# Modulated causal attention, then six window-attention layers with gated feed-forward

A Trainium2 kernel in raw Bass, and a series of changes to it. Each change is traced through the code, then its result is given.

The kernel has three parts that share `resT`: part A computes modulated causal attention over 8 sequences, part B runs six layers of window attention with a gated feed-forward, and part C scales and adds the result to the saved tokens. Part B is one software pipeline over `STEPS`, with 192 tiles of 128 tokens, in which each engine has its own instruction stream and different stages work on different tiles or sequences in one step. The vector engine sums the squares of the q and k heads into `sums`, the pool engine turns them into inverse norms in `rnorm` and scales `rc`, and the tensor engine transposes and multiplies. The sync engine loads weights, with one chunk of the next layer's projection passing through `w_raw` per sequence. Within a part, semaphores with running counts order the engines, and the memsets at the top of the pool block signal on `zeroed`.

## The inputs

The reference program's inputs, by name, type and shape:

~~~text
L0_attn_x: float32 [8, 512, 128]
L0_attn_Wq: float32 [128, 128]
L0_attn_Wk: float32 [128, 128]
L0_attn_Wv: float32 [128, 128]
L0_attn_Wo: float32 [128, 128]
L0_ffn_Wqkv: float32 [6, 128, 3072]
L0_ffn_q_scale: float32 [6, 64]
L0_ffn_k_scale: float32 [6, 64]
L0_ffn_Wo: float32 [6, 1024, 128]
L0_ffn_ln_g: float32 [6, 128]
L0_ffn_ln_b: float32 [6, 128]
L0_ffn_W1: float32 [6, 128, 682]
L0_ffn_b1: float32 [6, 682]
L0_ffn_W2: float32 [6, 341, 128]
L0_ffn_b2: float32 [6, 128]
L0_c: float32 [8, 128]
L0_wmod: float32 [128, 768]
~~~

## The kernel

This version passes the check below. Parts that the changes do not touch are left out, as marked.

~~~python
import concourse.bass as bass
from concourse import mybir
from contextlib import ExitStack
import math
import numpy as np
BATCH, TOKENS, DIM = 8, 512, 128
P = 128
TILES = TOKENS // P
A_HEADS = 16
A_HDIM = DIM // A_HEADS
DEPTH, HEADS, HDIM, WINDOW = 6, 16, 64, 32
INNER = HEADS * HDIM
FF = int(DIM * 4 * 2 / 3)
PAIRS = HEADS // 2
KEYS = 2 * WINDOW
QKV = 3 * INNER
WCHUNK = QKV // BATCH
NSEQ = DEPTH * BATCH
NT = NSEQ * TILES
MASKED = -1e30
FFC = [(0, 128), (128, 128), (256, FF - 256)]
VECS = 9
# ... lines 23 to 60 left out
class AttnTally:
    AHEAD = ["h", "q", "qr", "k", "kr"] + [f"g{i}" for i in range(6)]
    def __init__(self, steady, keep=lambda e: True):
        self.steady = [e for e in steady if keep(e)]
    def events(self, b):
        if not isinstance(b, int):
            return self.steady
        return [e for e in self.steady if (e in self.AHEAD and b < BATCH - 1) or (e[-1] == "'" and b > 0)
                or (e not in self.AHEAD and e[-1] != "'" and 0 <= b < BATCH)]
    def start(self, b):
        if isinstance(b, int):
            return sum(len(self.events(k)) for k in range(-1, b))
        return len(self.events(-1)) + len(self.events(0)) + (b - 1) * len(self.steady)
    def at(self, b, name):
        return self.start(b) + self.events(b).index(name) + 1
A_FILLS = ["g6", "g7", "v", "y'", "yt'", "h2'"] + AttnTally.AHEAD
A_BY_VECTOR = ("q", "qr", "k", "kr", "yt'")
A_FILL = AttnTally(A_FILLS)
A_ACT = AttnTally(A_FILLS, lambda e: e not in A_BY_VECTOR)
A_DVE = AttnTally(A_FILLS, lambda e: e in A_BY_VECTOR)
LAST_STEP = NT + 5
# ... lines 82 to 91 left out
RING = {fill: i for i, fill in enumerate(ring_order())}
def program(nc, t_in, out):
    f32, f32r, bf16 = mybir.dt.float32, mybir.dt.float32r, mybir.dt.bfloat16
    ALU, ACT, AX = mybir.AluOpType, mybir.ActivationFunctionType, mybir.AxisListType
    def need(eng, sem, value):
        if not isinstance(value, int) or value > 0:
            eng.wait_ge(sem, value)
    ctx = ExitStack()
    with ctx:
        def alloc(stack):
            return (lambda n, s, d=f32: stack.enter_context(nc.sbuf_tensor(n, s, d)),
                    lambda n, s, d=f32: stack.enter_context(nc.psum_tensor(n, s, d)),
                    lambda n: stack.enter_context(nc.semaphore(n)))
# ... lines 105 to 113 left out
        x_attended = nc.dram_tensor("x_attended", (P, BATCH * TILES, DIM), f32, kind="Internal").ap()
# ... lines 115 to 117 left out
CUBIC = math.sqrt(0.375)
RSQRT_PARTS = 2
RSQRT_STEPS = 1 + 4 + 3
def rsqrt(nc, dve, x, y, t, sem, base):
    first_guess(nc, x, y, sem)
    cubic(nc, dve, x, y, t, sem, base)
    newton(nc, dve, x, y, t, sem, base)
    dve.wait_ge(sem, base + RSQRT_STEPS)
def first_guess(nc, x, y, sem):
    i32, ALU = mybir.dt.int32, mybir.AluOpType
    nc.vector.tensor_scalar(y.bitcast(i32), x.bitcast(i32), -0.5, float(0x5F3759DF), ALU.mult, ALU.add).then_inc(sem, 1)
def cubic(nc, dve, x, y, t, sem, base):
    ALU = mybir.AluOpType
# ... lines 131 to 138 left out
def newton(nc, dve, x, y, t, sem, base):
    ALU = mybir.AluOpType
# ... lines 141 to 146 left out
def part_a(nc, t_in, alloc, need, x_attended, resT, ident, masks, causal_mask, ident_bf, mod, vecs):
    f32, f32r, bf16 = mybir.dt.float32, mybir.dt.float32r, mybir.dt.bfloat16
    ALU, ACT, AX = mybir.AluOpType, mybir.ActivationFunctionType, mybir.AxisListType
    ctx = ExitStack()
    with ctx:
        sb, ps, sem = alloc(ctx)
        LAG = 12
        RING = LAG // 4 + 1
# ... lines 155 to 206 left out
        NU, NQ = len(units), len(units) // 4
        by_act = [i % 2 == 0 for i in range(NU)]
        STEPS = NU + LAG + 4
# ... lines 210 to 216 left out
        def norms_before(b, ahead):
            if isinstance(b, int) and b in (-1, BATCH):
                return 0 if b < 0 else 2 * BATCH - 1
            return 2 * b + ahead
        def gbank(name):
            return gen[A_FILLS.index(name) % 2]
        def gfree(b, name):
            return (g_dve, A_DVE.at(b, name)) if name in A_BY_VECTOR else (g_act, A_ACT.at(b, name))
        def gfree_before(b, name):
            events = A_FILL.events(b)
            for e in reversed(events[:events.index(name)]):
                if gbank(e) is gbank(name):
                    return gfree(b, e)
            return g_act, A_ACT.start(b)
        xv = t_in["L0_attn_x"].rearrange("b (t p) d -> p (b t) d", p=P)
        @block.sync
        def _(sp):
            sp.dma_start(c_row[:, :], t_in["L0_c"]).then_inc(loaded, 16)
            for i, w in enumerate(("Wq", "Wk", "Wv", "Wo")):
                sp.dma_start(w_raw[:, i, :], t_in["L0_attn_" + w]).then_inc(loaded, 16)
            sp.dma_start(ident[:, :], t_in["ident"]).then_inc(loaded, 16)
            sp.dma_start(masks[:, :], t_in["masks"]).then_inc(loaded, 16)
            sp.dma_start(wmod[:, :, :], t_in["L0_wmod"].rearrange("k (m f) -> k m f", m=6)).then_inc(loaded, 16)
            sp.dma_start(rows[:, 0:P], t_in["L0_ffn_ln_g"]).then_inc(loaded, 16)
            sp.dma_start(rows[:, P:2 * P], t_in["L0_ffn_ln_b"]).then_inc(loaded, 16)
            sp.dma_start(rows[:, 2 * P:3 * P], t_in["L0_ffn_b2"]).then_inc(loaded, 16)
            sp.dma_start(rows[:, 3 * P:], t_in["L0_ffn_b1"]).then_inc(loaded, 16)
            sp.dma_start(rope[:, :, :], t_in["a_rope"]).then_inc(loaded, 16)
            sp.dma_start(sel_raw[:, :, :], t_in["a_sel"].rearrange("p g s f -> p (g s) f")).then_inc(loaded, 16)
            sp.dma_start(xtok[:, :, :], xv).then_inc(x_in, 16)
            with nc.sync.Fori(1, BATCH) as b:
                sp.wait_ge(g_dve, A_DVE.at(b, "yt'"))
                tiles = bass.ds((b - 1) * TILES, TILES)
                sp.dma_start(x_attended[:, tiles, :], xtok[:, tiles, :]).then_inc(kept, 16)
            sp.wait_ge(g_dve, A_DVE.at(BATCH, "yt'"))
            tiles = slice((BATCH - 1) * TILES, BATCH * TILES)
            sp.dma_start(x_attended[:, tiles, :], xtok[:, tiles, :]).then_inc(kept, 16)
            sp.wait_ge(kept, 16 * BATCH)
        NLOAD = 14 * 16
# ... lines 256 to 258 left out
        def _(pe):
# ... lines 260 to 282 left out
            def body(b, cur, prev, nxt):
                def fill(name, body):
                    need(pe, *gfree_before(b, name))
                    body(gbank(name)).then_inc(g_fill, 1)
                def transposes4(src):
                    def body(bank):
                        for j in range(TILES):
                            last = nc.tensor.transpose(bank[:, j * P:(j + 1) * P], src(j), ident[:, :])
                        return last
                    return body
                def project(w, src):
                    return lambda bank: nc.tensor.matmul(bank[:, :], w, src, start=True, stop=True)
# ... lines 295 to 320 left out
                def turn(i):
# ... lines 322 to 324 left out
                    if i >= 2:
                        pe.wait_ge(t_act if by_act[i] else t_dve, b * (NU // 2) + i // 2)
                    for k in range(j + 1):
                        last = nc.tensor.transpose(pt[i % 2][:, k * P:(k + 1) * P],
# ... lines 329 to 346 left out
                def output(bank):
                    for g in range(4):
                        last = nc.tensor.matmul(bank[:, :], wo_rows[:, g, :], oT[:, g, :], start=(g == 0), stop=(g == 3))
                    return last
# ... lines 351 to 397 left out
                def out(name, *args, **kw):
                    act.wait_ge(g_fill, A_FILL.at(b, name))
                    nc.scalar.activation(*args, **kw).then_inc(g_act, 1)
                def stack_out(name):
                    g, c = divmod(int(name[1:]), 2)
                    out(name, qkG[:, c, g, :], gbank(name)[:, :], ACT.Copy)
# ... lines 404 to 410 left out
                def group_out(g):
                    act.wait_ge(o_full, b * NQ + 4 * g + 4)
                    nc.scalar.activation(oT[:, g, :], po[:, :], ACT.Copy).then_inc(o_act, 1)
# ... lines 414 to 452 left out
        @block.gpsimd
        def _(pool):
            nc.gpsimd.memset(values[:, :, :, :], 0.0).then_inc(val_z, 1)
            with nc.gpsimd.Fori(0, BATCH) as b:
                for u in range(NQ):
                    w = (u % 4 + 1) * P
                    pool.wait_ge(rd_d, b * NQ + u + 1)
                    pr = prob[:, u % RING, :, 0:w]
                    nc.gpsimd.tensor_tensor(pr, pr, rden[:, u % 2, :].rearrange("p (h o) -> p h o", o=1)
                                            .broadcast_to([P, 4, w]), ALU.mult).then_inc(scaled, 1)
        @block.vector
        def _(dve):
# ... lines 465 to 479 left out
            gates = mod[:, 2:6:3, :]
            nc.vector.tensor_scalar(both, both, 1.0, None, ALU.add).then_inc(mod_d, 1)
            nc.vector.tensor_scalar(sgn[:, :, :], gates, 0.0, 2.0, ALU.is_ge, ALU.mult).then_inc(mod_d, 1)
            dve.wait_ge(mod_d, 2)
            nc.vector.tensor_scalar(sgn[:, :, :], sgn[:, :, :], -1.0, None, ALU.add).then_inc(mod_d, 1)
            dve.wait_ge(mod_d, 3)
            nc.vector.tensor_tensor(gates, gates, sgn[:, :, :], ALU.mult).then_inc(mod_d, 1)
            dve.wait_ge(mod_d, 4)
            nc.vector.scalar_tensor_tensor(gates, gates, 0.25, sgn[:, :, :], ALU.max, ALU.mult).then_inc(mod_d, 1)
            dve.wait_ge(mod_d, 5)
            dve.wait_ge(x_in, 16)
            def body(b, cur, prev, nxt):
                def norm(seq, ahead, part):
# ... lines 493 to 497 left out
                    if part == 1:
# ... lines 499 to 503 left out
                        nc.vector.tensor_scalar(var[:, :].rearrange("p (t o) -> p t o", o=1), mv[:, :, 1:2], 1e-5, None,
                                                ALU.add).then_inc(st, 1)
                        dve.wait_ge(st, base + 9)
                        first_guess(nc, var[:, :], rstd[:, :], rstd_d)
# ... lines 508 to 511 left out
                    if part == 2 + RSQRT_PARTS:
                        dve.wait_ge(rstd_d, root + RSQRT_STEPS)
                        for j in range(TILES):
                            nc.vector.tensor_scalar(xn[:, j:j + 1, :], xtok[:, bass.ds(seq * TILES + j, 1), :], mv[:, j, 0:1],
# ... lines 516 to 522 left out
                for i in range(NU + LAG + 1):
# ... lines 524 to 526 left out
                    if prev and i == 10:
                        dve.wait_ge(g_fill, A_FILL.at(b, "yt'"))
                        xb = xtok[:, bass.ds((b - 1) * TILES, TILES), :]
                        nc.vector.tensor_tensor(xb, gbank("yt'")[:, :].rearrange("p (t f) -> p t f", t=TILES), xb,
                                                ALU.add).then_inc(g_dve, 1)
                        dve.wait_ge(*gfree(b, "yt'"))
                        dve.sem_inc(passed, 1)
# ... lines 534 to 542 left out
                    if nxt and 28 <= i < 32:
# ... lines 544 to 547 left out
                        if r:
                            dve.wait_ge(*gfree(b, name))
                            nc.vector.tensor_tensor(rot1[:, c, :], rot1[:, c, :], rot2[:, c, :], ALU.add).then_inc(rope_a, 1)
                    if nxt and i in (31, 33):
                        c = (i - 31) // 2
# ... lines 553 to 569 left out
def part_b(nc, t_in, alloc, need, resT, ident, win_mask, ident_bf, vecs):
    f32, f32r, bf16 = mybir.dt.float32, mybir.dt.float32r, mybir.dt.bfloat16
    ALU, ACT, AX = mybir.AluOpType, mybir.ActivationFunctionType, mybir.AxisListType
    ctx = ExitStack()
    with ctx:
# ... lines 575 to 582 left out
        rope0 = sb("rope0", [P, 2, TILES, 2, HDIM])
        rope = sb("rope_b", [P, 2, TILES, 2, HDIM])
        qks = sb("qks", [P, 2, HDIM])
        mean_w = sb("mean_w", [P, P])
        xa_hi = sb("xa_hi", [P, WINDOW + TOKENS], f32r)
        xa_lo = sb("xa_lo", [P, WINDOW + TOKENS], f32r)
        squares = sb("squares", [P, 2, INNER])
        sums = sb("sums", [P, 2 * HEADS + TILES])
        rnorm = sb("rnorm", [P, 2, 2 * HEADS + TILES])
        minus_half = sb("minus_half", [P, 2 * HEADS + TILES])
        rc = sb("rc", [P, 2, 2, INNER])
        rs = sb("rs", [P, 2, INNER])
        qT = sb("qT", [P, PAIRS, P])
        kT = sb("kT", [P, PAIRS, WINDOW + TOKENS])
        prob = [sb(f"prob_b{i}", [P, PAIRS, 2, KEYS]) for i in range(2)]
        rmax = sb("rmax", [P, 2, PAIRS])
        rsum = sb("rsum", [P, PAIRS, 2])
        rinv = sb("rinv", [P, PAIRS, 2])
        pT = sb("pT", [P, PAIRS, P])
# ... lines 602 to 612 left out
        scr = ps("scr", [P, 2, PAIRS, KEYS])
        qks_in = sem("qks_in"); consts_in = sem("consts_in"); raw_in = sem("raw_in"); wo_in = sem("wo_in")
        w1_in = sem("w1_in"); w2_in = sem("w2_in"); moved = sem("moved")
        zeroed = sem("zeroed"); pe_passed = sem("pe_passed"); sp_passed = sem("sp_passed"); act_passed = sem("act_passed")
        w_hi_done = sem("w_hi_done"); w_lo_done = sem("w_lo_done")
        x_hi_done = sem("x_hi_done"); x_lo_done = sem("x_lo_done")
        rope_done = sem("rope_done"); vec_done = sem("vec_done")
        proj_full = sem("proj_full"); sq_done = sem("sq_done"); ss_done = sem("ss_done")
        straight_done = sem("straight_done"); turned_done = sem("turned_done"); add_done = sem("add_done")
        clamp_done = sem("clamp_done"); rn_done = sem("rn_done"); unit_done = sem("unit_done")
        ring_full = sem("ring_full"); ring_free = sem("ring_free")
        scr_full = sem("scr_full"); max_done = sem("max_done"); sub_done = sem("sub_done")
        exp_done = sem("exp_done"); sum_done = sem("sum_done"); inv_done = sem("inv_done"); prob_done = sem("prob_done")
        attn_full = sem("attn_full"); attn_added = sem("attn_added"); xs_done = sem("xs_done")
        mean_full = sem("mean_full"); centred = sem("centred"); xq_done = sem("xq_done")
        var_full = sem("var_full"); var_read = sem("var_read"); spread_done = sem("spread_done")
        spread_full = sem("spread_full"); normed = sem("normed"); h_done = sem("h_done")
        gelu_full = sem("gelu_full"); lin_full = sem("lin_full"); gelu_done = sem("gelu_done"); gated = sem("gated")
        down_full = sem("down_full"); ffn_read = sem("ffn_read"); res_done = sem("res_done")
# ... lines 632 to 637 left out
        HALVES = [slice(0, half_tokens), slice(half_tokens, TOKENS)]
        STEPS = range(-3, LAST_STEP + 1)
        def tile(k):
            return 0 <= k < NT
        def seq_at(g, lag):
            n, r = divmod(g - lag, TILES)
            return n if r == 0 and 0 <= n < NSEQ else None
        def starts_layer(n):
            return n is not None and n % BATCH == 0
        def ring_bank(name, k):
            return ring[RING[name, k] % 2]
        def proj_bank(c, k):
            return proj[c][:, k * 512:(k + 1) * 512]
        @block.sync
        def _(sp):
            sp.dma_start(rope0[:, :, :, :, :], t_in["b_rope"]).then_inc(consts_in, 16)
            def load_qks(layer):
                for c, name in enumerate(("L0_ffn_q_scale", "L0_ffn_k_scale")):
                    sp.dma_start(qks[:, c, :], t_in[name][layer:layer + 1, :].broadcast_to([P, HDIM])).then_inc(qks_in, 16)
            def load_wo(layer):
                sp.dma_start(wo[:, :, :], t_in["L0_ffn_Wo"][layer, :, :].rearrange("(c p) f -> p c f", p=P)).then_inc(wo_in, 16)
            def load_w1(layer):
                sp.dma_start(w1[:, :], t_in["L0_ffn_W1"][layer, :, :]).then_inc(w1_in, 16)
            def load_w2(layer):
                w2v = t_in["L0_ffn_W2"]
                sp.dma_start(w2[:, 0:2, :], w2v[layer, 0:2 * P, :].rearrange("(c p) f -> p c f", p=P)).then_inc(w2_in, 16)
                sp.dma_start(w2[0:FF - 2 * P, 2, :], w2v[layer, 2 * P:FF, :]).then_inc(w2_in, 16)
            def load_chunk(i):
                layer, s = divmod(i, BATCH)
                sp.dma_start(w_raw[:, :], wqkv[layer, :, s * WCHUNK:(s + 1) * WCHUNK]).then_inc(raw_in, 16)
            load_qks(0)
            for s in range(BATCH):
                chunk = slice(s * WCHUNK, (s + 1) * WCHUNK)
                sp.dma_start(first_raw[:, chunk], wqkv[0, :, chunk]).then_inc(raw_in, 16)
            load_wo(0)
            load_w1(0)
            load_w2(0)
            sp.wait_ge(w_lo_done, BATCH)
            load_chunk(BATCH)
            for k in range(NT):
                n, j = divmod(k, TILES)
                sp.wait_ge(ring_free, RING["V1", k] + 1)
                sp.sem_inc(sp_passed, 1)
                if k:
                    sp.wait_ge(ring_full, RING["O1", k - 1] + 1)
                own, before = vown[:, k % 2, :, :, :], vown[:, 1 - k % 2, :, :, :]
                for dst, b, rows, src, s in ((64, 0, 64, own[0:64], 1), (0, 0, 64, own[64:P], 1),
                                             (32, 1, 96, own[0:96], 0), (0, 1, 32, before[96:P], 0),
                                             (0, 2, 64, own[32:96], 1), (96, 2, 32, own[0:32], 1),
                                             (64, 2, 32, before[96:P], 1)):
                    sp.dma_start(vmoved[dst:dst + rows, b, :, :], src[:, s, :, :]).then_inc(moved, 16)
                if j == 1 and n + BATCH + 1 < NSEQ:
                    sp.wait_ge(w_lo_done, BATCH + n + 1)
                    load_chunk(BATCH + n + 1)
                if j == 1 and n and n % BATCH == 0:
                    sp.wait_ge(attn_full, 2 * n)
                    load_wo(n // BATCH)
                if j == 1 and n > 1 and n % BATCH == 1:
                    sp.wait_ge(lin_full, 3 * (n - 1))
                    load_w1(n // BATCH)
                if j == 2 and n > 1 and n % BATCH == 1:
                    sp.wait_ge(down_full, n - 1)
                    load_w2(n // BATCH)
                if j == 2 and n % BATCH == 0 and n + BATCH < NSEQ:
                    sp.wait_ge(rope_done, 6 * (n // BATCH) + 6)
                    load_qks(n // BATCH + 1)
        @block.tensor
        def _(pe):
            pe.wait_ge(zeroed, 7)
            def begin(name, k):
                i = RING[name, k]
                need(pe, ring_free, i - 1)
                return ring[i % 2]
            def proj_emptied(c, k):
                u = 2 * min(k, NT - 1) + c + 1
                pe.wait_ge(turned_done, u)
                pe.wait_ge(sq_done, u)
            def split_product(bank, x_cols, w_cols):
                nc.tensor.matmul(bank, xa_hi[:, x_cols], w_cols(w_hi), start=True, stop=False)
                nc.tensor.matmul(bank, xa_hi[:, x_cols], w_cols(w_lo), start=False, stop=False)
                return nc.tensor.matmul(bank, xa_lo[:, x_cols], w_cols(w_hi), start=False, stop=True)
            def project(c, k):
                q, j = divmod(k, TILES)
                if c == 0 and j == 0:
                    pe.wait_ge(x_lo_done, 4 * q + 2)
                    pe.wait_ge(w_lo_done, BATCH * (q // BATCH + 1))
                if c == 0 and j == 2:
                    pe.wait_ge(x_lo_done, 4 * q + 4)
# ... lines 726 to 737 left out
                def cols(w):
                    return w[:, par, 2 * INNER:3 * INNER].rearrange("p (q h d) -> p q h d", h=2, d=HDIM)[:, :, b, :]
                split_product(bank[:, :], slice(WINDOW + j * P, WINDOW + (j + 1) * P), cols).then_inc(ring_full, 1)
            def transpose_qk(k, i):
                half, c = divmod(i, 2)
                if half == 0:
                    pe.wait_ge(unit_done, 2 * k + c + 1)
                bank = begin(f"T{i}", k)
                for p in range(4):
                    o = (4 * half + p) * P
                    last = nc.tensor.transpose(bank[:, p * P:(p + 1) * P], rc[:, k % 2, c, o:o + P], ident[:, :])
                last.then_inc(ring_full, 1)
# ... lines 750 to 807 left out
            def mean(n, g):
                pe.wait_ge(xs_done, 2 * n + 2)
                proj_emptied(1, g + 1)
                nc.tensor.matmul(proj_bank(1, 1), mean_w[:, :], xs[:, :], start=True, stop=True).then_inc(mean_full, 1)
            def variance(n, g):
                pe.wait_ge(xq_done, n + 1)
                proj_emptied(0, g + 1)
                for i in range(TILES):
                    last = nc.tensor.matmul(proj_bank(0, 1)[:, i:i + 1], xq[:, i * P:(i + 1) * P], mean_w[:, 0:1],
                                            start=True, stop=True)
                last.then_inc(var_full, 1)
            def spread(n, g):
                pe.wait_ge(spread_done, n + 1)
                proj_emptied(1, g + 1)
                for i in range(TILES):
                    last = nc.tensor.transpose(proj_bank(1, 1)[:, i * P:(i + 1) * P], dev[:, i, :], ident[:, :])
                last.then_inc(spread_full, 1)
            def feed_up(bank, i):
                o, w = FFC[i % 3]
                o += FF if i < 3 else 0
                return nc.tensor.matmul(bank[0:w, :], w1[:, o:o + w], xc[:, :], start=True, stop=True)
# ... lines 829 to 836 left out
            for g in STEPS:
# ... lines 838 to 842 left out
                if up is not None:
                    pe.wait_ge(w1_in, 16 * (up // BATCH + 1))
                    pe.wait_ge(h_done, up + 1)
                    feed_up(begin("up", up), 0).then_inc(ring_full, 1)
                if tile(g + 1):
                    if j == 0 and rest is not None:
# ... lines 849 to 854 left out
                    if j == 3 and up is not None:
                        pe.wait_ge(normed, up + 1)
                    if j == 3 and seq_at(g, 3) is not None:
                        pe.wait_ge(attn_added, 2 * seq_at(g, 3) + 1)
                    project(1, g + 1)
                if up is not None:
                    proj_emptied(0, g + 1)
                    feed_up(proj_bank(0, 0), 3).then_inc(lin_full, 1)
                if tile(g):
                    values(g, 0)
                    values(g, 1)
                if rest is not None:
                    pe.wait_ge(gelu_done, 3 * rest + 2)
                    proj_emptied(0, g + 1)
                    feed_up(proj_bank(0, 0), 5).then_inc(lin_full, 1)
                if seq_at(g, 9) is not None:
                    feed_down(seq_at(g, 9), g)
                if seq_at(g, 6) is not None:
                    variance(seq_at(g, 6), g)
                if up is not None:
                    pe.wait_ge(gated, 3 * up + 1)
                    feed_up(proj_bank(0, 0), 1).then_inc(gelu_full, 1)
                if tile(g):
                    transpose_qk(g, 3)
# ... lines 879 to 886 left out
                if up is not None:
                    proj_emptied(1, g + 1)
                    feed_up(proj_bank(1, 0), 2).then_inc(gelu_full, 1)
                if tile(g - 1):
                    weigh(g - 1)
                if seq_at(g, 5) is not None:
                    mean(seq_at(g, 5), g)
                if up is not None:
                    feed_up(proj_bank(1, 1), 4).then_inc(lin_full, 1)
                if tile(g + 2):
                    if j == 0 and rest is not None:
# ... lines 898 to 900 left out
                    if j == 2 and seq_at(g, 6) is not None:
                        pe.wait_ge(var_read, seq_at(g, 6) + 1)
                    if j == 3 and up is not None:
                        pe.wait_ge(gelu_done, 3 * up + 2)
                    project(0, g + 2)
                if seq_at(g, 4) is not None:
                    output(seq_at(g, 4), 1, g)
                if seq_at(g, 6) is not None:
                    spread(seq_at(g, 6), g)
                if seq_at(g, 2) is not None:
                    output(seq_at(g, 2), 0, g)
                if tile(g + 1):
                    transpose_qk(g + 1, 0)
                    transpose_qk(g + 1, 1)
        @block.scalar
        def _(act):
            act.wait_ge(zeroed, 7)
            def stage_hi(n, half):
                if n >= BATCH:
                    act.wait_ge(res_done, n - BATCH + 1)
                for rows, col, tok, width in stage[half]:
                    nc.scalar.activation(xa_hi[rows, col:col + width], resT[rows, n % BATCH, tok:tok + width],
                                         ACT.Copy).then_inc(x_hi_done, 1)
            def split_hi(i, src):
                layer, s = divmod(i, BATCH)
                nc.scalar.activation(w_hi[:, layer % 2, s * WCHUNK:(s + 1) * WCHUNK], src, ACT.Copy).then_inc(w_hi_done, 1)
            def empty(name, k, dst, src):
                act.wait_ge(ring_full, RING[name, k] + 1)
                nc.scalar.activation(dst, src, ACT.Copy).then_inc(ring_free, 1)
            def by_pair(name, k, q):
                return ring_bank(name, k)[:, :].rearrange("p (q k) -> p q k", q=q)
# ... lines 932 to 943 left out
            def values_out(k, b):
                if b == 0:
                    need(act, moved, k * 7 * 16)
                empty(f"V{b}", k, vown[:, k % 2, b, :, :], by_pair(f"V{b}", k, PAIRS))
            def probs_out(k, i):
                empty(f"P{i}", k, pT[:, 4 * i:4 * i + 4, :], by_pair(f"P{i}", k, 4))
# ... lines 950 to 954 left out
            def gelu(n, i, src, ready, count):
                w = FFC[i][1]
                act.wait_ge(ready, count)
                return nc.scalar.activation(hid[0:w, i, :], src[0:w, :], ACT.Gelu, bias=vec[0:w, 6 + i:7 + i])
# ... lines 959 to 961 left out
            for g in STEPS:
# ... lines 963 to 967 left out
                if up is not None:
                    gelu(up, 0, ring_bank("up", up), ring_full, RING["up", up] + 1).then_inc(ring_free, 1)
                    act.wait_ge(ring_free, RING["up", up] + 1)
                    act.sem_inc(gelu_done, 1)
                if tile(g + 1):
# ... lines 973 to 986 left out
                if seq_at(g, 9) is not None:
                    n = seq_at(g, 9)
                    act.wait_ge(down_full, n + 1)
                    nc.scalar.activation(xc[:, :], proj_bank(0, 1), ACT.Identity, bias=vec[:, 2:3]).then_inc(ffn_read, 1)
                if tile(g - 1):
                    probs_out(g - 1, 0)
                if up is not None:
                    gelu(up, 1, proj_bank(0, 0), gelu_full, 2 * up + 1).then_inc(gelu_done, 1)
                if g % TILES == 3 and BATCH <= (g + 1) // TILES + BATCH < NSEQ:
                    i = (g + 1) // TILES + BATCH
# ... lines 997 to 1002 left out
                if up is not None:
                    gelu(up, 2, proj_bank(1, 0), gelu_full, 2 * up + 2).then_inc(gelu_done, 1)
                if tile(g - 1):
                    attention_out(g - 1, 0)
# ... lines 1007 to 1024 left out
                    qk_out(g + 1, 1)
        @block.gpsimd
        def _(pool):
            nc.gpsimd.memset(xa_hi[:, 0:WINDOW + 1].bitcast(f32), 0.0).then_inc(zeroed, 1)
            nc.gpsimd.memset(xa_lo[:, 0:WINDOW + 1].bitcast(f32), 0.0).then_inc(zeroed, 1)
            nc.gpsimd.memset(kT[:, :, 0:WINDOW], 0.0).then_inc(zeroed, 1)
            nc.gpsimd.memset(xs[:, 0:1], 0.0).then_inc(zeroed, 1)
            nc.gpsimd.memset(mean_w[:, :], 1.0 / DIM).then_inc(zeroed, 1)
            nc.gpsimd.memset(vown[:, 1, :, :, :], 0.0).then_inc(zeroed, 1)
            nc.gpsimd.memset(minus_half[:, :], -0.5).then_inc(zeroed, 1)
            pool.wait_ge(consts_in, 16)
            def split_lo(i, src):
                layer, s = divmod(i, BATCH)
                chunk = slice(s * WCHUNK, (s + 1) * WCHUNK)
                pool.wait_ge(w_hi_done, i + 1)
                nc.gpsimd.tensor_tensor(w_lo[:, layer % 2, chunk], src, w_hi[:, layer % 2, chunk].bitcast(f32),
                                        ALU.subtract).then_inc(w_lo_done, 1)
            def load_vec(layer):
                nc.gpsimd.tensor_copy(vec[:, :], vecs[:, :, layer]).then_inc(vec_done, 1)
            def stage_lo(n, half):
                count = 4 * n + 2 * half
                for i, (rows, col, tok, width) in enumerate(stage[half]):
                    pool.wait_ge(x_hi_done, count + i + 1)
                    need(pool, x_lo_done, count + i)
                    nc.gpsimd.tensor_tensor(xa_lo[rows, col:col + width], resT[rows, n % BATCH, tok:tok + width],
                                            xa_hi[rows, col:col + width].bitcast(f32), ALU.subtract).then_inc(x_lo_done, 1)
                pool.wait_ge(x_lo_done, count + 2)
            def make_rope(half, n):
                tiles = slice(2 * half, 2 * half + 2)
                need(pool, turned_done, n * 8 - 4 + 4 * half)
                pool.wait_ge(qks_in, 32 * (n // BATCH + 1))
                nc.gpsimd.tensor_tensor(rope[:, 0, tiles, :, :], rope0[:, 0, tiles, :, :],
                                        qks[:, :, :].rearrange("p (o c) d -> p o c d", o=1).broadcast_to([P, 2, 2, HDIM]), ALU.mult).then_inc(rope_done, 1)
                for s in range(2):
                    h, o = slice(32 * s, 32 * s + 32), slice(32 - 32 * s, 64 - 32 * s)
                    nc.gpsimd.tensor_tensor(rope[:, 1, tiles, :, h], rope0[:, 1, tiles, :, h],
                                            qks[:, :, o].rearrange("p (o c) d -> p o c d", o=1).broadcast_to([P, 2, 2, HDIM // 2]), ALU.mult).then_inc(rope_done, 1)
            def add_halves(c, k):
                pool.wait_ge(turned_done, 2 * k + c + 1)
                nc.gpsimd.tensor_tensor(rc[:, k % 2, c, :], rc[:, k % 2, c, :], rs[:, c, :], ALU.add).then_inc(add_done, 1)
            def inverse_norms(k, m):
                lo = 0 if tile(k) else 2 * HEADS
                hi = 2 * HEADS + (TILES if m is not None else 0)
                if tile(k):
                    pool.wait_ge(ss_done, 2 * k + 2)
                if m is not None:
                    pool.wait_ge(var_read, m + 1)
                    need(pool, spread_done, m)
                nc.gpsimd.tensor_scalar(rnorm[:, k % 2, lo:hi], sums[:, lo:hi], 1e-24, None, ALU.max).then_inc(clamp_done, 1)
                pool.wait_ge(clamp_done, min(k, NT) + 1)
                nc.gpsimd.tensor_tensor(rnorm[:, k % 2, lo:hi], rnorm[:, k % 2, lo:hi], minus_half[:, lo:hi], ALU.pow).then_inc(rn_done, 1)
            def scale_heads(c, k):
                pool.wait_ge(rn_done, k + 1)
                pool.wait_ge(add_done, 2 * k + c + 1)
                dst = rc[:, k % 2, c, :].rearrange("p (h d) -> p h d", h=HEADS)
                nc.gpsimd.tensor_tensor(dst, dst, rnorm[:, k % 2, c * HEADS:(c + 1) * HEADS].rearrange(
                    "p (h o) -> p h o", o=1).broadcast_to([P, HEADS, HDIM]), ALU.mult).then_inc(unit_done, 1)
            for s in range(BATCH):
                split_lo(s, first_raw[:, s * WCHUNK:(s + 1) * WCHUNK])
            load_vec(0)
            for g in STEPS:
                if starts_layer(seq_at(g, -3)):
# ... lines 1087 to 1095 left out
                if tile(g - 1):
                    k = g - 1
                    pool.wait_ge(inv_done, k + 1)
                    pr = prob[k % 2][:, :, :, :]
                    nc.gpsimd.tensor_tensor(
                        pr, pr, rinv[:, :, :].rearrange("p q (s o) -> p q s o", o=1).broadcast_to([P, PAIRS, 2, KEYS]),
                        ALU.mult).then_inc(prob_done, 1)
                if g % TILES == 0 and BATCH <= g // TILES + BATCH < NSEQ:
                    split_lo(g // TILES + BATCH, w_raw[:, :])
                if tile(g + 1):
                    add_halves(0, g + 1)
                if seq_at(g, -1) is not None:
                    stage_lo(seq_at(g, -1), 1)
                if tile(g + 1):
                    add_halves(1, g + 1)
                if tile(g + 1) or seq_at(g, 6) is not None:
                    inverse_norms(g + 1, seq_at(g, 6))
                if seq_at(g, 9) is not None:
                    n = seq_at(g, 9)
                    pool.wait_ge(ffn_read, n + 1)
                    nc.gpsimd.tensor_tensor(resT[:, n % BATCH, :], xc[:, :], resT[:, n % BATCH, :], ALU.add).then_inc(res_done, 1)
                    if n % BATCH == BATCH - 1 and n < NSEQ - 1:
                        load_vec(n // BATCH + 1)
        @block.vector
        def _(dve):
            dve.wait_ge(zeroed, 7)
            dve.wait_ge(consts_in, 16)
            def turns_of(c, k):
                n, j = divmod(k, TILES)
                u = 2 * k + c
                if c:
                    dve.wait_ge(sq_done, u + 1)
                else:
                    dve.wait_ge(proj_full, u + 1)
                    dve.wait_ge(rope_done, 6 * (n // BATCH) + (3 if j < 2 else 6))
                src = proj[c][:, :].rearrange("p (h s d) -> p h s d", h=HEADS, s=2)
                need(dve, unit_done, u - 3)
                nc.vector.tensor_tensor(
                    rc[:, k % 2, c, :].rearrange("p (h d) -> p h d", h=HEADS),
                    proj[c][:, :].rearrange("p (h d) -> p h d", h=HEADS),
                    rope[:, 0, j, c:c + 1, :].broadcast_to([P, HEADS, HDIM]), ALU.mult).then_inc(straight_done, 1)
                need(dve, add_done, u - 1)
                tab = rope[:, 1, j, c, :].rearrange("p (o s d) -> p o s d", o=1, s=2)
                nc.vector.tensor_tensor(rs[:, c, :].rearrange("p (h s d) -> p h s d", h=HEADS, s=2), src[:, :, ::-1, :],
                                        tab.broadcast_to([P, HEADS, 2, HDIM // 2]), ALU.mult).then_inc(turned_done, 1)
            def square_sums(c, k):
                dve.wait_ge(sq_done, 2 * k + c + 1)
                if c == 0:
                    need(dve, rn_done, k)
                nc.vector.tensor_reduce(sums[:, c * HEADS:(c + 1) * HEADS],
                                        squares[:, c, :].rearrange("p (h d) -> p h d", h=HEADS),
                                        AX.X, ALU.add).then_inc(ss_done, 1)
            def read_variance(m, k):
                dve.wait_ge(var_full, m + 1)
                need(dve, rn_done, min(k, NT))
                nc.vector.tensor_scalar(sums[:, 2 * HEADS:], proj_bank(0, 1)[:, 0:TILES], 1e-5, None, ALU.add).then_inc(var_read, 1)
            def widen_deviation(k):
                dve.wait_ge(rn_done, min(k, NT) + 1)
                nc.vector.tensor_copy(dev, rnorm[:, k % 2, 2 * HEADS:].rearrange("p (t o) -> p t o", o=1)
                                      .broadcast_to([P, TILES, P])).then_inc(spread_done, 1)
            def add_attention(n, half):
                cols = HALVES[half]
                dve.wait_ge(attn_full, 2 * n + half + 1)
                nc.vector.tensor_tensor(resT[:, n % BATCH, cols], proj_bank(1, half)[:, cols], resT[:, n % BATCH, cols],
                                        ALU.add).then_inc(attn_added, 1)
            def gate(n, i):
                w = FFC[i][1]
                bank = (proj_bank(0, 0), proj_bank(1, 1), proj_bank(0, 0))[i]
                dve.wait_ge(gelu_done, 3 * n + i + 1)
                dve.wait_ge(lin_full, 3 * n + i + 1)
                nc.vector.scalar_tensor_tensor(hid[0:w, i, :], bank[0:w, :], vec[0:w, 3 + i:4 + i],
                                               hid[0:w, i, :], ALU.add, ALU.mult).then_inc(gated, 1)
            for g in STEPS:
                up, rest = seq_at(g, 7), seq_at(g, 8)
                if up is not None:
                    widen_deviation(g)
                if rest is not None:
                    gate(rest, 1)
                if seq_at(g, 6) is not None:
                    n = seq_at(g, 6)
                    dve.wait_ge(mean_full, n + 1)
                    need(dve, res_done, n)
                    nc.vector.tensor_tensor(xc[:, :], xs[:, :], proj_bank(1, 1), ALU.subtract).then_inc(centred, 1)
                if up is not None:
                    dve.wait_ge(spread_full, up + 1)
                    nc.vector.tensor_tensor(xc[:, :], xc[:, :], proj_bank(1, 1), ALU.mult).then_inc(normed, 1)
                if tile(g + 1):
                    turns_of(0, g + 1)
# ... lines 1184 to 1187 left out
                if tile(g - 1):
                    k = g - 1
                    dve.wait_ge(exp_done, k + 1)
                    nc.vector.tensor_reduce(rsum[:, :, :], prob[k % 2][:, :, :, :], AX.X, ALU.add).then_inc(sum_done, 1)
                    dve.wait_ge(sum_done, k + 1)
                    need(dve, prob_done, k)
                    nc.vector.reciprocal(rinv[:, :, :], rsum[:, :, :]).then_inc(inv_done, 1)
                if tile(g + 1):
                    square_sums(0, g + 1)
                if up is not None:
                    gate(up, 0)
                if tile(g + 1):
                    turns_of(1, g + 1)
                if rest is not None:
                    gate(rest, 2)
                if tile(g + 1):
                    square_sums(1, g + 1)
                if seq_at(g, 6) is not None:
                    read_variance(seq_at(g, 6), g + 1)
                if tile(g):
                    dve.wait_ge(scr_full, g + 1)
                    nc.vector.tensor_reduce(rmax[:, :, :], scr[:, :, :, :], AX.X, ALU.max).then_inc(max_done, 1)
                    dve.wait_ge(max_done, g + 1)
                    nc.vector.tensor_tensor(
                        prob[g % 2][:, :, :, :].rearrange("p q s k -> p s q k"), scr[:, :, :, :],
                        rmax[:, :, :].rearrange("p s (q o) -> p s q o", o=1).broadcast_to([P, 2, PAIRS, KEYS]),
                        ALU.subtract).then_inc(sub_done, 1)
def part_c(nc, out, alloc, need, x_attended, resT, ident, mod):
    f32 = mybir.dt.float32
    ALU, ACT = mybir.AluOpType, mybir.ActivationFunctionType
    ctx = ExitStack()
    with ctx:
# ... lines 1220 to 1226 left out
        def _(act):
            for b in range(BATCH):
                nc.scalar.activation(resT[:, b, :], resT[:, b, :], ACT.Copy, scale=mod[:, 5, b:b + 1]).then_inc(scaled, 1)
        @block.tensor
        def _(pe):
            for b in range(BATCH):
                pe.wait_ge(scaled, b + 1)
                need(pe, added, b - 1)
                for j in range(TILES):
                    last = nc.tensor.transpose(yt[b % 2][:, j * P:(j + 1) * P], resT[:, b, j * P:(j + 1) * P], ident[:, :])
                last.then_inc(turned, 1)
        @block.vector
        def _(dve):
            for b in range(BATCH):
                dve.wait_ge(x_back, 16 * BATCH)
                dve.wait_ge(turned, b + 1)
                xb = xtok[:, b * TILES:(b + 1) * TILES, :]
                nc.vector.tensor_tensor(xb, yt[b % 2][:, :].rearrange("p (t f) -> p t f", t=TILES), xb, ALU.add).then_inc(added, 1)
        @block.sync
        def _(sp):
            for b in range(BATCH):
                tiles = slice(b * TILES, (b + 1) * TILES)
                sp.dma_start(xtok[:, tiles, :], x_attended[:, tiles, :]).then_inc(x_back, 16)
            for b in range(BATCH):
                sp.wait_ge(added, b + 1)
                sp.dma_start(ov[:, b, :, :], xtok[:, b * TILES:(b + 1) * TILES, :]).then_inc(stored, 16)
            sp.wait_ge(stored, 16 * BATCH)
_INS = ['L0_attn_x', 'L0_attn_Wq', 'L0_attn_Wk', 'L0_attn_Wv', 'L0_attn_Wo', 'L0_ffn_Wqkv', 'L0_ffn_q_scale',
        'L0_ffn_k_scale', 'L0_ffn_Wo', 'L0_ffn_ln_g', 'L0_ffn_ln_b', 'L0_ffn_W1', 'L0_ffn_b1', 'L0_ffn_W2',
        'L0_ffn_b2', 'L0_c', 'L0_wmod']
def kernel(**inputs):
# ... lines 1258 to 1265 left out
    for name, a in given.items():
        arrays[f"in_{name}"] = a
        args[name] = nc.dram_tensor(f"in_{name}", a.shape, _mybir.dt.from_np(a.dtype), kind="ExternalInput").ap()
    o = nc.dram_tensor("out_0", (BATCH, TOKENS, DIM), _mybir.dt.float32, kind="ExternalOutput").ap()
# ... lines 1270 to 1273 left out
~~~

## The check

Each version is built for the chip and then run in the instruction-level simulator with its race detector on. The run must end, and the outputs must be finite and agree with the reference within bounds. A version can fail by a data race (a PSUM bank conflict among them), a semaphore race, a deadlock, NaN or inf, wrong values, a read of memory that it has not written, or a refusal by the build. The simulator fills memory that was never written with NaN and refuses most reads of bytes that still belong to an earlier tile.

## Change 1, to the kernel above

~~~diff
--- before.py
+++ after.py
@@ -703,7 +703,7 @@
                     load_qks(n // BATCH + 1)
         @block.tensor
         def _(pe):
-            pe.wait_ge(zeroed, 7)
+            pe.wait_ge(zeroed, 6)
             def begin(name, k):
                 i = RING[name, k]
                 need(pe, ring_free, i - 1)
@@ -914,7 +914,7 @@
                     transpose_qk(g + 1, 1)
         @block.scalar
         def _(act):
-            act.wait_ge(zeroed, 7)
+            act.wait_ge(zeroed, 6)
             def stage_hi(n, half):
                 if n >= BATCH:
                     act.wait_ge(res_done, n - BATCH + 1)
~~~

The waits on `zeroed` at the top of the tensor and scalar blocks go from 7 to 6, while the pool block still issues seven memsets. Two things are to be checked: whether a count of 6 on `zeroed` means that the six memsets before that of `minus_half` have landed, and whether no tensor or scalar instruction depends on the memset of `minus_half` without another wait that covers it.

The pool block issues seven memsets in a row, each with `.then_inc(zeroed, 1)`: `xa_hi`, `xa_lo`, `kT`, `xs`, `mean_w`, `vown`, and `minus_half` last. The Trainium skill, page "GPSIMD Engine Reference", says that a core starts an instruction once it has finished its share of the one in front, and that an instruction completes when all eight cores have drained their writes. The seventh increment cannot stand in for one of the first six, so a count of 6 means that those six buffers are filled.

`minus_half` has three printed uses: its allocation, its memset and the `ALU.pow` instruction of `inverse_norms`, on the pool engine. The first call, for `k` = 0, stands behind `pool.wait_ge(ss_done, 2 * k + 2)`. Both counts come from `square_sums` on the vector engine, whose block still opens with `dve.wait_ge(zeroed, 7)`. The tensor engine reads what the power leads to as the scaled `rc`, through `unit_done` in `transpose_qk`, and as `dev`, through `spread_done` in `spread`; both counts follow the power. No tensor or scalar read of the seventh buffer is left uncovered.

Verdict: it passes the check.

Result: the version passed the check.

## Change 2, on top of change 1

~~~diff
--- before.py
+++ after.py
@@ -589,7 +589,7 @@
         squares = sb("squares", [P, 2, INNER])
         sums = sb("sums", [P, 2 * HEADS + TILES])
         rnorm = sb("rnorm", [P, 2, 2 * HEADS + TILES])
-        minus_half = sb("minus_half", [P, 2 * HEADS + TILES])
+        rtmp = sb("rtmp", [P, 2 * HEADS + TILES])
         rc = sb("rc", [P, 2, 2, INNER])
         rs = sb("rs", [P, 2, INNER])
         qT = sb("qT", [P, PAIRS, P])
@@ -1031,7 +1031,6 @@
             nc.gpsimd.memset(xs[:, 0:1], 0.0).then_inc(zeroed, 1)
             nc.gpsimd.memset(mean_w[:, :], 1.0 / DIM).then_inc(zeroed, 1)
             nc.gpsimd.memset(vown[:, 1, :, :, :], 0.0).then_inc(zeroed, 1)
-            nc.gpsimd.memset(minus_half[:, :], -0.5).then_inc(zeroed, 1)
             pool.wait_ge(consts_in, 16)
             def split_lo(i, src):
                 layer, s = divmod(i, BATCH)
@@ -1062,19 +1061,8 @@
             def add_halves(c, k):
                 pool.wait_ge(turned_done, 2 * k + c + 1)
                 nc.gpsimd.tensor_tensor(rc[:, k % 2, c, :], rc[:, k % 2, c, :], rs[:, c, :], ALU.add).then_inc(add_done, 1)
-            def inverse_norms(k, m):
-                lo = 0 if tile(k) else 2 * HEADS
-                hi = 2 * HEADS + (TILES if m is not None else 0)
-                if tile(k):
-                    pool.wait_ge(ss_done, 2 * k + 2)
-                if m is not None:
-                    pool.wait_ge(var_read, m + 1)
-                    need(pool, spread_done, m)
-                nc.gpsimd.tensor_scalar(rnorm[:, k % 2, lo:hi], sums[:, lo:hi], 1e-24, None, ALU.max).then_inc(clamp_done, 1)
-                pool.wait_ge(clamp_done, min(k, NT) + 1)
-                nc.gpsimd.tensor_tensor(rnorm[:, k % 2, lo:hi], rnorm[:, k % 2, lo:hi], minus_half[:, lo:hi], ALU.pow).then_inc(rn_done, 1)
             def scale_heads(c, k):
-                pool.wait_ge(rn_done, k + 1)
+                pool.wait_ge(rn_done, (k + 1) * RSQRT_STEPS)
                 pool.wait_ge(add_done, 2 * k + c + 1)
                 dst = rc[:, k % 2, c, :].rearrange("p (h d) -> p h d", h=HEADS)
                 nc.gpsimd.tensor_tensor(dst, dst, rnorm[:, k % 2, c * HEADS:(c + 1) * HEADS].rearrange(
@@ -1108,8 +1096,6 @@
                     stage_lo(seq_at(g, -1), 1)
                 if tile(g + 1):
                     add_halves(1, g + 1)
-                if tile(g + 1) or seq_at(g, 6) is not None:
-                    inverse_norms(g + 1, seq_at(g, 6))
                 if seq_at(g, 9) is not None:
                     n = seq_at(g, 9)
                     pool.wait_ge(ffn_read, n + 1)
@@ -1118,7 +1104,7 @@
                         load_vec(n // BATCH + 1)
         @block.vector
         def _(dve):
-            dve.wait_ge(zeroed, 7)
+            dve.wait_ge(zeroed, 6)
             dve.wait_ge(consts_in, 16)
             def turns_of(c, k):
                 n, j = divmod(k, TILES)
@@ -1141,18 +1127,29 @@
             def square_sums(c, k):
                 dve.wait_ge(sq_done, 2 * k + c + 1)
                 if c == 0:
-                    need(dve, rn_done, k)
+                    need(dve, rn_done, k * RSQRT_STEPS)
                 nc.vector.tensor_reduce(sums[:, c * HEADS:(c + 1) * HEADS],
                                         squares[:, c, :].rearrange("p (h d) -> p h d", h=HEADS),
                                         AX.X, ALU.add).then_inc(ss_done, 1)
-            def read_variance(m, k):
-                dve.wait_ge(var_full, m + 1)
-                need(dve, rn_done, min(k, NT))
-                nc.vector.tensor_scalar(sums[:, 2 * HEADS:], proj_bank(0, 1)[:, 0:TILES], 1e-5, None, ALU.add).then_inc(var_read, 1)
-            def widen_deviation(k):
-                dve.wait_ge(rn_done, min(k, NT) + 1)
-                nc.vector.tensor_copy(dev, rnorm[:, k % 2, 2 * HEADS:].rearrange("p (t o) -> p t o", o=1)
-                                      .broadcast_to([P, TILES, P])).then_inc(spread_done, 1)
+            def norms_of(k, m):
+                lo = 0 if tile(k) else 2 * HEADS
+                hi = 2 * HEADS + (TILES if m is not None else 0)
+                i = min(k, NT)
+                if tile(k):
+                    dve.wait_ge(ss_done, 2 * k + 2)
+                    ss = sums[:, 0:2 * HEADS]
+                    nc.vector.tensor_scalar(ss, ss, 1e-24, None, ALU.max).then_inc(clamp_done, 1)
+                if m is not None:
+                    dve.wait_ge(var_full, m + 1)
+                    nc.vector.tensor_scalar(sums[:, 2 * HEADS:], proj_bank(0, 1)[:, 0:TILES], 1e-5, None, ALU.add).then_inc(var_read, 1)
+                    dve.wait_ge(var_read, m + 1)
+                if tile(k):
+                    dve.wait_ge(clamp_done, k + 1)
+                    need(dve, unit_done, 2 * k - 2)
+                rsqrt(nc, dve, sums[:, lo:hi], rnorm[:, k % 2, lo:hi], rtmp[:, lo:hi], rn_done, i * RSQRT_STEPS)
+                if m is not None:
+                    nc.vector.tensor_copy(dev, rnorm[:, k % 2, 2 * HEADS:].rearrange("p (t o) -> p t o", o=1)
+                                          .broadcast_to([P, TILES, P])).then_inc(spread_done, 1)
             def add_attention(n, half):
                 cols = HALVES[half]
                 dve.wait_ge(attn_full, 2 * n + half + 1)
@@ -1167,8 +1164,6 @@
                                                hid[0:w, i, :], ALU.add, ALU.mult).then_inc(gated, 1)
             for g in STEPS:
                 up, rest = seq_at(g, 7), seq_at(g, 8)
-                if up is not None:
-                    widen_deviation(g)
                 if rest is not None:
                     gate(rest, 1)
                 if seq_at(g, 6) is not None:
@@ -1202,8 +1197,8 @@
                     gate(rest, 2)
                 if tile(g + 1):
                     square_sums(1, g + 1)
-                if seq_at(g, 6) is not None:
-                    read_variance(seq_at(g, 6), g + 1)
+                if tile(g + 1) or seq_at(g, 6) is not None:
+                    norms_of(g + 1, seq_at(g, 6))
                 if tile(g):
                     dve.wait_ge(scr_full, g + 1)
                     nc.vector.tensor_reduce(rmax[:, :, :], scr[:, :, :, :], AX.X, ALU.max).then_inc(max_done, 1)
~~~

The inverse square roots move from the pool's `inverse_norms` to `norms_of` on the vector engine, which calls `rsqrt`; `minus_half` and its memset go, and `dev` is widened there. Two things are to be checked: whether every wait on `rn_done` matches `RSQRT_STEPS` increments per call, and whether `rnorm[:, k % 2]` is rewritten only after `scale_heads` has read tile `k - 2`'s norms.

`rsqrt` runs `first_guess`, `cubic` and `newton` on `rn_done` and closes with `dve.wait_ge(sem, base + RSQRT_STEPS)`, where `RSQRT_STEPS = 1 + 4 + 3` is 8. `norms_of` passes the base `i * RSQRT_STEPS` with `i = min(k, NT)`. Tiles 0 to 191 give bases 0 to 1528, and the single later call, for sequence 47 at g = 194, gives 1536, so the bases rise by 8 without a gap. `scale_heads` waits for `(k + 1) * RSQRT_STEPS`, the end of call `k`. `square_sums` waits for `k * RSQRT_STEPS`, the end of call `k - 1`. Each matches.

`scale_heads` adds one to `unit_done` per half, two per tile. Before writing `rnorm[:, k % 2, lo:hi]`, the vector engine passes `need(dve, unit_done, 2 * k - 2)`, which covers both reads of tile `k - 2`. `turns_of(1, k)` has already asked for `u - 3`, the same number, so no new circle arises. The call at g = 194 writes only columns 32 to 35, outside what `scale_heads` reads. `dev` is next widened four steps later, after the vector engine has passed `dve.wait_ge(spread_full, up + 1)` for the transposes that read it. The six memsets left meet the vector block's wait of 6.

Verdict: it passes the check.

Result: the version passed the check.

## Change 3, on top of change 2

~~~diff
--- before.py
+++ after.py
@@ -672,7 +672,6 @@
             load_wo(0)
             load_w1(0)
             load_w2(0)
-            sp.wait_ge(w_lo_done, BATCH)
             load_chunk(BATCH)
             for k in range(NT):
                 n, j = divmod(k, TILES)
~~~

The sync block no longer waits for `w_lo_done` to reach `BATCH` before `load_chunk(BATCH)` loads `w_raw`. Two things are to be checked: whether `w_raw` shares no bytes with data that the first layer's splits still read, and whether the waits on `raw_in` for the `first_raw` chunks still prove those chunks landed when the load of `w_raw` may be in flight on the same semaphore.

`load_chunk(BATCH)` writes `w_raw[:, :]`. The first layer's `split_lo` calls read slices of `first_raw`, and `w_raw` is a source of `split_lo` only from `split_lo(g // TILES + BATCH, w_raw[:, :])` on. What decides is the semaphore count.

The eight `first_raw` loads and `load_chunk(BATCH)` each add 16 to `raw_in`. A wait that covers all eight chunks asks for 8 × 16 = 128. Between the eighth chunk and the ninth load stand `load_wo(0)`, `load_w1(0)` and `load_w2(0)`, which are issued and not waited for. Nine loads can therefore be in flight, with 144 counts due.

The Trainium skill, page "DMA: Bandwidth & Descriptors", says that a DMA's engines finish independently, each posting its own +1, and that a later DMA's early counts can fill an earlier one's wait on a shared semaphore. Eight engines that have posted nine counts and eight that have posted seven give 72 + 56 = 128, while half of them still owe their part of the eighth chunk. The wait on `raw_in` can pass on either set of increments: a semaphore race.

Verdict: it fails with a semaphore race.

Result: the version failed with a semaphore race.

~~~text
SemaphoreRace: Activation (I-48364) waits for semaphore $143 raw_in >= 128, which can be met by SP (I-5042) (incremented it to 16), SP (I-5043) (incremented it to 32), SP (I-5044) (incremented it to 48), SP (I-5045) (incremented it to 64), SP (I-5046) (incremented it to 80), SP (I-5047) (incremented it to 96), SP (I-5048) (incremented it to 112), SP (I-5049) (incremented it to 128) and also by SP (I-5043) (incremented it to 32), SP (I-5044) (incremented it to 48), SP (I-5045) (incremented it to 64), SP (I-5046) (incremented it to 80), SP (I-5047) (incremented it to 96), SP (I-5048) (incremented it to 112), SP (I-5049) (incremented it to 128), SP (I-5054) (incremented it to 144): on hardware the wait may pass after either.
~~~

## Change 4, on top of change 1

~~~diff
--- before.py
+++ after.py
@@ -1031,7 +1031,6 @@
             nc.gpsimd.memset(xs[:, 0:1], 0.0).then_inc(zeroed, 1)
             nc.gpsimd.memset(mean_w[:, :], 1.0 / DIM).then_inc(zeroed, 1)
             nc.gpsimd.memset(vown[:, 1, :, :, :], 0.0).then_inc(zeroed, 1)
-            nc.gpsimd.memset(minus_half[:, :], -0.5).then_inc(zeroed, 1)
             pool.wait_ge(consts_in, 16)
             def split_lo(i, src):
                 layer, s = divmod(i, BATCH)
@@ -1118,7 +1117,7 @@
                         load_vec(n // BATCH + 1)
         @block.vector
         def _(dve):
-            dve.wait_ge(zeroed, 7)
+            dve.wait_ge(zeroed, 6)
             dve.wait_ge(consts_in, 16)
             def turns_of(c, k):
                 n, j = divmod(k, TILES)
~~~

The memset of `minus_half` is removed, and the vector block's wait on `zeroed` goes from 7 to 6, as in the tensor and scalar blocks. Two things are to be checked: whether the memsets that remain bring `zeroed` to the count all three blocks wait for, and whether `minus_half` holds -0.5 when `inverse_norms` reads it in the `ALU.pow` instruction.

Six memsets remain in the pool block, for `xa_hi`, `xa_lo`, `kT`, `xs`, `mean_w` and `vown`, and each adds one to `zeroed`. The tensor and scalar blocks wait for 6 in the version it starts from, and the vector block now waits for 6 as well. The count reaches 6 with no wait in front of any memset, so all three blocks start.

`minus_half` is still allocated with 36 columns, and `inverse_norms` still reads it. The deleted memset was the only printed instruction that wrote it. In step g = -1 the pool calls `inverse_norms(0, None)`, with `lo` = 0 and `hi` = 32. Once `ss_done` is 2, the clamp writes `rnorm[:, 0, 0:32]`, and `clamp_done` reaches 1. The power then takes `minus_half[:, lo:hi]` as its exponent. No instruction of part B has put anything there: the bytes are fill, or what a tensor of part A left when its `ExitStack` closed. Every semaphore wait up to this point is met, so the run arrives at the power and fails on that read of unwritten memory.

Verdict: it reads memory that it has not written, or goes out of bounds.

Result: the version read memory that it had not written, or went out of bounds.

~~~text
RuntimeError: Attempt to read data for sbuf tensor minus_half (id: 61) accessed memory that's potentially conflicting with
  - qkG (line 102, 
~~~
